# A change to a kernel

A Trainium2 kernel in raw Bass. Each change is traced through the code before it is run; then its result is given, and at the end why.

## The inputs

From the reference program:

~~~python
kernel_name = 'mk_adj_preln_d4_adj_r2_ec4d1a'
~~~

The reference program's inputs, by name, type and shape:

~~~text
x: float32 [8, 1024, 128]
adj: int32 [8, 1024, 1024]
nodemask: float32 [8, 1024]
L0_gnn_weight: float32 [3, 128, 128]
L0_gnn_w_ih: float32 [384, 128]
L0_gnn_w_hh: float32 [384, 128]
L0_gnn_b_ih: float32 [384]
L0_gnn_b_hh: float32 [384]
L1_gnn_Wq: float32 [128, 128]
L1_gnn_Wk: float32 [128, 128]
L1_gnn_Wv: float32 [128, 128]
L1_gnn_Wo: float32 [128, 128]
L1_gnn_bo: float32 [128]
L2_gnn_W: float32 [128, 128]
L2_gnn_a: float32 [256, 1]
L3_gnn_W: float32 [128, 128]
L3_gnn_a: float32 [256, 1]
~~~

## The kernel

This version passes the check below. Parts that the changes do not touch are left out, as marked.

~~~python
from contextlib import ExitStack
import concourse.bass as bass
from concourse import mybir
F32, BF16, I32 = mybir.dt.float32, mybir.dt.bfloat16, mybir.dt.int32
ACT = mybir.ActivationFunctionType
ALU = mybir.AluOpType
P = 128
G, N, D = 8, 1024, 128
T = N // P
HALF = N // 2
TH = T // 2
LAYERS = 3
# ... lines 13 to 28 stand in the diff
        def sem(name):
            return ctx.enter_context(nc.semaphore(name))
        w0_s = sb("w0_s", [P, LAYERS, D])
        wih_s = sb("wih_s", [P, 3 * D])
        whh_s = sb("whh_s", [P, 3 * D])
# ... lines 34 to 52 stand in the diff
        noedge = sb("noedge", [P, T, N], BF16)
        noedge_t = sb("noedge_t", [P, T, N], BF16)
        stage = sb("stage", [P, STAGES, N], I32)
        xs = sb("xs", [P, T, D])
        xn = sb("xn", [P, T, D])
        hT = sb("hT", [P, N])
        stats = sb("stats", [P, T, 6])
        mv = sb("mv", [P, T, 2])
        nt1 = sb("nt1", [P, T]); nt2 = sb("nt2", [P, T]); nt3 = sb("nt3", [P, T])
# ... lines 62 to 72 stand in the diff
        fcol = sb("fcol", [P, T, 2])
        mf2 = sb("mf2", [P, T]); gx = sb("gx", [P, T]); gm = sb("gm", [P, T])
        rinv = sb("rinv", [P, T])
        psum = ctx.enter_context(nc.psum_tensor("banks", [P, 8, HALF], F32))
        def two_banks(k):
# ... lines 78 to 125 stand in the diff
                sp.dma_start(dst, src).then_inc(weights_in, 16)
            for t in range(T):
                if t >= STAGES and t % STAGES == 0:
                    sp.wait_ge(pre_done, t)
                sp.dma_start(stage[:, t % STAGES, :], adj[0, t * P:(t + 1) * P, :]).then_inc(pre_in, 16)
            sp.wait_ge(pre_done, T)
            with sp.Fori(0, G) as g:
# ... lines 133 to 145 stand in the diff
                sp.wait_ge(S["stored"], 16)
# ... lines 147 to 158 stand in the diff
                    pool.wait_ge(stage_in[k], 16 * (n // STAGES + 1))
                    dst = (noedge, noedge_t)[n // T]
                    pool.tensor_scalar(dst[:, t, :], stage[:, k, :], 0.0, NO_EDGE, ALU.is_le, ALU.mult
                                       ).then_inc(stage_used[k], 1)
                pool.sem_inc(resumed, 1)
                pool.wait_ge(graph_done, 4 * (g + 1))
                pool.sem_inc(resumed, 1)
                for s in per_graph:
                    pool.sem_clear(s)
                pool.sem_inc(cleared, 1)
                pool.wait_ge(cleared, g + 1)
                pool.sem_inc(resumed, 1)
        def stage_tiles_done(eng, upto):
            for k in range(STAGES):
                eng.wait_ge(stage_used[k], (upto - k + STAGES - 1) // STAGES)
        @block.vector
        def _(dve):
            v = nc.vector
            dve.wait_ge(weights_in, 16 * len(loads))
            v.tensor_copy(identb_s[:], ident_s[:]).then_inc(consts_ready, 1)
            v.tensor_tensor(brz_s[:], bih_s[:], bhh_s[:], ALU.add).then_inc(consts_ready, 1)
            for t in range(T):
                if t % STAGES == 0:
                    dve.wait_ge(pre_in, 16 * (t + STAGES))
                v.tensor_scalar(edge01[:, t, :], stage[:, t % STAGES, :], 0.0, None, ALU.not_equal).then_inc(pre_done, 1)
            with dve.Fori(0, G) as g:
                links = [0]
                def link(ins):
                    links[0] += 1
                    ins.then_inc(S["chain"], 1)
                    dve.wait_ge(S["chain"], links[0])
                def normalise(k):
                    for t in range(T):
                        last = v.bn_stats(stats[:, t, :], xs[:, t, :])
                    link(last)
                    for t in range(T):
                        last = v.bn_aggr(mv[:, t, :], stats[:, t, :])
                    link(last)
                    link(v.tensor_scalar(nt1[:], mv[:, :, 1], EPS, None, ALU.add))
# ... lines 198 to 207 left out
                    for t in range(T):
                        v.tensor_scalar(xn[:, t, :], xs[:, t, :], mv[:, t, 0:1], y[:, t:t + 1],
                                        ALU.subtract, ALU.mult).then_inc(S["norm_ready"], 1)
                dve.wait_ge(S["x_in"], 32)
                normalise(0)
                for l in range(LAYERS):
                    for h in range(2):
                        c = slice(h * HALF, (h + 1) * HALF)
                        dve.wait_ge(S["m1_ready"], 2 * l + h + 1)
                        v.tensor_tensor(res1[:, c], psum[:, h, :], m1[:, c], ALU.subtract).then_inc(S["res_ready"], 1)
                    for h in range(2):
                        c = slice(h * HALF, (h + 1) * HALF)
                        dve.wait_ge(S["m2_ready"], 2 * l + h + 1)
                        v.tensor_tensor(m3[:, c], res1[:, c], m2[:, c], ALU.subtract).then_inc(S["m3_ready"], 1)
                    for h in range(2):
# ... lines 223 to 228 left out
                        v.tensor_tensor(tT[:, c], psum[:, 2 + h, :], tT[:, c], ALU.add).then_inc(S["t_ready"], 1)
                    for h in range(2):
                        c = slice(h * HALF, (h + 1) * HALF)
                        dve.wait_ge(S["nT_ready"], 2 * l + h + 1)
                        link(v.tensor_tensor(tT[:, c], hT[:, c], nT[:, c], ALU.subtract))
                        dve.wait_ge(S["zT_ready"], 2 * l + h + 1)
                        link(v.tensor_tensor(tT[:, c], tT[:, c], zT[:, c], ALU.mult))
                        v.tensor_tensor(hT[:, c], tT[:, c], nT[:, c], ALU.add).then_inc(S["h_ready"], 1)
                for h in range(2):
                    dve.wait_ge(S["back_ready"], h + 1)
                    o = xs[:, h * TH:(h + 1) * TH, :].rearrange("p t d -> p (t d)")
# ... lines 240 to 281 stand in the diff
                                        ).then_inc(stage_used[n % STAGES], 1)
# ... lines 283 to 294 stand in the diff
                        dve.wait_ge(S["wh_psum"], 2 * k + h + 1)
                        v.tensor_copy(wh[:, h * TH:(h + 1) * TH, 0:D],
# ... lines 297 to 302 stand in the diff
                            dve.wait_ge(S["chain"], links[0] - 1)
                        v.tensor_tensor_reduce(junk[:, t % 2, :], two_banks(5), noedge[:, t, :], 1.0, LOWEST,
                                               ALU.add, ALU.max, mf2[:, t:t + 1]).then_inc(S["chain"], 1)
                        links[0] += 1
                    dve.wait_ge(S["chain"], links[0])
                    dve.wait_ge(S["fcol_saved"], k + 1)
                    link(v.tensor_tensor(gx[:], mf2[:], fcol[:, :, 0], ALU.add))
                    link(v.scalar_tensor_tensor(out=gm[:], in0=gx[:], scalar=SLOPE, in1=gx[:], op0=ALU.mult, op1=ALU.max))
                    v.tensor_tensor(diag.rearrange("p (t n) -> p t n", t=T), ident_s[:, None, :].to_broadcast([P, T, P]),
                                    gm[:, :, None].to_broadcast([P, T, P]), ALU.mult).then_inc(S["diag_ready"], 1)
# ... lines 313 to 319 left out
                    for t in range(T):
# ... lines 321 to 324 left out
                        v.tensor_tensor(y, y, mrow, ALU.subtract).then_inc(S["shifted_ready"], 1)
# ... lines 326 to 341 left out
                    if k == 0:
# ... lines 343 to 345 left out
                        link(v.scalar_tensor_tensor(out=xs_flat, in0=gexp, scalar=-1.0, in1=xs_flat, op0=ALU.add, op1=ALU.add))
                    else:
                        v.scalar_tensor_tensor(out=xs_flat, in0=gup, scalar=0.0, in1=xs_flat, op0=ALU.max, op1=ALU.add
# ... lines 349 to 351 left out
        def _(act):
            a = nc.scalar
            def turn_in(k):
# ... lines 355 to 361 stand in the diff
                    for h in range(2):
                        c = slice(h * HALF, (h + 1) * HALF)
                        act.wait_ge(S["msg_ready"], 2 * l + h + 1)
                        a.copy(m1[:, c], psum[:, h, :]).then_inc(S["m1_ready"], 1)
                    for h in range(2):
                        c = slice(h * HALF, (h + 1) * HALF)
                        act.wait_ge(S["res_ready"], 2 * l + h + 1)
                        a.copy(m2[:, c], res1[:, c]).then_inc(S["m2_ready"], 1)
                    for h in range(2):
                        c = slice(h * HALF, (h + 1) * HALF)
                        act.wait_ge(S["agg_ready"], 2 * l + h + 1)
                        a.copy(aggT[:, c], psum[:, 2 + h, :]).then_inc(S["aggT_ready"], 1)
                    for h in range(2):
                        c = slice(h * HALF, (h + 1) * HALF)
# ... lines 376 to 378 left out
                        a.activation(zT[:, c], psum[:, 6 + h, :], ACT.Sigmoid, bias=brz_s[:, 1:2]).then_inc(S["zT_ready"], 1)
                    for h in range(2):
                        c = slice(h * HALF, (h + 1) * HALF)
# ... lines 382 to 387 stand in the diff
                    for u in range(4 * T):
                        n = 4 * T * hp + u
                        act.wait_ge(S["score_ready"], n + 1)
                        if n >= PROBS:
                            act.wait_ge(S["pv_done"], (n - PROBS) // 4 + 1)
                        a.activation(work[:, n % PROBS, :], psum[:, 4 + n % 3, :], ACT.Exp).then_inc(S["prob_ready"], 1)
# ... lines 394 to 403 stand in the diff
                    for h in range(2):
                        act.wait_ge(S["whT_psum"], 2 * k + h + 1)
# ... lines 406 to 412 stand in the diff
                        if t >= 2:
                            act.wait_ge(S["gprob_ready"], k * T + t - 1)
                        a.activation(workn[:, t % 2, :], two_banks(1 + 2 * (t % 2)), ACT.Identity,
                                     bias=fcol[:, t, 1:2]).then_inc(S["gsum_ready"], 1)
                    add_f2(0)
                    for h in range(2):
                        act.wait_ge(S["mrow_psum"], 2 * k + h + 1)
                        a.copy(mrow[:, h * HALF:(h + 1) * HALF], psum[:, (0, 7)[h], :]).then_inc(S["mrow_ready"], 1)
                    add_f2(1)
                    for t in range(T):
# ... lines 423 to 425 left out
                        a.activation(workn[:, 2 + t % 2, :], workn[:, t % 2, :], ACT.Exp).then_inc(S["gprob_ready"], 1)
# ... lines 427 to 433 left out
        def _(pe):
            mm = nc.tensor.matmul
            def turn_out(k):
                for h in range(2):
                    pe.wait_ge(S["norm_ready"], k * T + (h + 1) * TH)
# ... lines 439 to 445 stand in the diff
                    for h in range(2):
                        if l == 0:
                            pe.wait_ge(S["hT_ready"], h + 1)
                            if h == 0:
                                pe.wait_ge(S["hT_ready"], 2)
                        else:
                            pe.wait_ge(S["h_ready"], 2 * (l - 1) + h + 1)
                        for t in range(TH):
                            last = mm(psum[:, h, t * P:(t + 1) * P], hT[:, (h * TH + t) * P:(h * TH + t + 1) * P],
# ... lines 455 to 460 left out
                    for part, (m, ready) in enumerate(((m1, "m1_ready"), (m2, "m2_ready"), (m3, "m3_ready"))):
                        for s in range(T):
                            if s % TH == 0:
                                pe.wait_ge(S[ready], 2 * l + s // TH + 1)
# ... lines 465 to 473 left out
                    for h in range(2):
                        c = slice(h * HALF, (h + 1) * HALF)
                        pe.wait_ge(S["aggT_ready"], 2 * l + h + 1)
                        mm(psum[:, 4 + h, :], wih_s[:, 0:D], aggT[:, c], start=False, stop=True).then_inc(S["r_ready"], 1)
                        mm(psum[:, 2 + h, :], wih_s[:, 2 * D:3 * D], aggT[:, c], start=True, stop=True).then_inc(S["n_ready"], 1)
                        mm(psum[:, 6 + h, :], wih_s[:, D:2 * D], aggT[:, c], start=False, stop=True).then_inc(S["z_ready"], 1)
                for h in range(2):
                    pe.wait_ge(S["h_ready"], 2 * (LAYERS - 1) + h + 1)
                    for t in range(TH):
                        last = nc.tensor.transpose(psum[:, h, t * P:(t + 1) * P],
                                                   hT[:, (h * TH + t) * P:(h * TH + t + 1) * P], ident_s[:])
                    last.then_inc(S["back_ready"], 1)
# ... lines 486 to 546 stand in the diff
                    if kt == 0 and hp >= 1:
                        pe.wait_ge(S["pair_saved"], hp)
                    for j in range(4):
# ... lines 550 to 578 stand in the diff
                fill(("wo",))
                for k in range(2):
                    turn_out(2 + k)
                    pe.wait_ge(S["hT_ready"], 2 * (3 + k))
                    for h in range(2):
                        mm(psum[:, h, :], gw_s[:, k, :], hT[:, h * HALF:(h + 1) * HALF],
                           start=True, stop=True).then_inc(S["whT_psum"], 1)
                    for h in range(2):
                        for t in range(TH):
                            last = mm(psum[:, 2 + h, t * P:(t + 1) * P], hT[:, (h * TH + t) * P:(h * TH + t + 1) * P],
                                      gw_s[:, k, :], start=True, stop=True)
                        last.then_inc(S["wh_psum"], 1)
                    pe.wait_ge(S["whT_ready"], 2 * (k + 1))
                    for h in range(2):
                        last = mm(psum[:, 5 + h, :], garep_s[:, k, 1, :], whT[:, h * HALF:(h + 1) * HALF], start=True, stop=True)
                    last.then_inc(S["f2_ready"], 1)
                    for t in range(T):
                        last = mm(psum[:, 0, 2 * t:2 * t + 2], whT[:, t * P:(t + 1) * P], ga_s[:, k, :], start=True, stop=True)
                    last.then_inc(S["fcol_ready"], 1)
                    for h in range(2):
                        mm(psum[:, (4, 7)[h], :], garep_s[:, k, 0, :], whT[:, h * HALF:(h + 1) * HALF],
                           start=True, stop=True).then_inc(S["f1_psum"], 1)
                    pe.wait_ge(S["wh_ready"], 2 * (k + 1))
                    pe.wait_ge(S["f1_ready"], 2 * (k + 1))
                    def gat_scores(t):
                        if t >= 2:
                            pe.wait_ge(S["gsum_ready"], k * T + t - 1)
# ... lines 606 to 616 stand in the diff
                    pe.wait_ge(S["diag_ready"], k + 1)
                    pe.wait_ge(S["fcol_saved"], k + 1)
                    for h in range(2):
                        mm(psum[:, (0, 7)[h], :], ones_s[:], diag[:, h * HALF:(h + 1) * HALF],
                           start=True, stop=True).then_inc(S["mrow_psum"], 1)
                    pe.wait_ge(S["mrow_ready"], 2 * (k + 1))
                    for t in range(T):
                        pe.wait_ge(S["gprob_ready"], k * T + t + 1)
                        for i in range(T):
                            last = mm(psum[:, 5 + i // 3, (i % 3) * OW:(i % 3) * OW + D + 1],
                                      workn[:, 2 + t % 2, i * P:(i + 1) * P], wh[:, t, 0:D + 1],
                                      start=(t == 0 and i % 3 == 0), stop=(t == T - 1), skip_group_check=True)
# ... lines 629 to 631 left out
                end_graph(pe, g)
def kernel(x, adj, nodemask, L0_gnn_weight, L0_gnn_w_ih, L0_gnn_w_hh, L0_gnn_b_ih, L0_gnn_b_hh,
           L1_gnn_Wq, L1_gnn_Wk, L1_gnn_Wv, L1_gnn_Wo, L1_gnn_bo, L2_gnn_W, L2_gnn_a, L3_gnn_W, L3_gnn_a):
# ... lines 635 to 644 stand in the diff
        for b in range(2):
            o[:, b, :, b, :HD] = rows
# ... lines 647 to 655 stand in the diff
        "x": x, "adj": adj, "adj_t": adj.transpose(0, 2, 1),
# ... lines 657 to 669 stand in the diff
    for name, a in arrays.items():
        feed["in_" + name] = np.ascontiguousarray(a)
        args.append(nc.dram_tensor("in_" + name, a.shape, mybir.dt.from_np(a.dtype), kind="ExternalInput").ap())
    out = nc.dram_tensor("out", (G, N, D), F32, kind="ExternalOutput").ap()
    build(nc, *args, out)
    return run(nc, [feed], core_ids=[0]).results[0]["out"]
~~~

## The check

Each version is built for the chip and then run in the instruction-level simulator with its race detector on. The run must end, and the outputs must be finite and agree with the reference within bounds. A version can fail by a data race, a semaphore race, a deadlock, NaN or inf, wrong values, a read of memory that it has not written, or a refusal by the build. The simulator fills memory that was never written with NaN and refuses most reads of bytes that still belong to an earlier tile.

## Change 1, to the kernel above

~~~diff
--- before.py
+++ after.py
@@ -13,16 +13,21 @@
 HEADS, HD = 8, 16
 PAIRS = HEADS // 2
 SLOT = 32
+Q_BLOCKS = (0, 0, 1, 0, 2, 1)
+K_BLOCKS = (0, 1, 0, 2, 0, 1)
+ROWS = HD * len(Q_BLOCKS)
+PARTS = 3
 SLOPE = 0.2
 EPS = 1e-5
 NO_EDGE = -float(2 ** 100)
 LOWEST = -3.0e38
 NEWTON = 4
+ROWS_AHEAD = 3
 STAGES = 4
 PROBS = 16
 OW = 132
-def build(nc, x, adj, adj_t, nodemask, w0, wih_t, whh_t, bih, bhh, wq, wk, wv, wo, bo, kbias,
-          gat_w, gat_a, gat_arep, ident, slot_sum, slot_first, out):
+def build(nc, x, adj, adj_t, nodemask, w0, wih_t, whh_t, bih, bhh, wq, wk, wv, wo, bo,
+          gat_w, gat_a, gat_arep, ident, slot_sum, minus_part, out):
     with ExitStack() as ctx:
         def sb(name, shape, dt=F32):
             return ctx.enter_context(nc.sbuf_tensor(name, shape, dt))
@@ -34,19 +39,19 @@
         bih_s = sb("bih_s", [P, 3])
         bhh_s = sb("bhh_s", [P, 3])
         brz_s = sb("brz_s", [P, 3])
-        wq_s = sb("wq_s", [P, PAIRS, P])
-        wk_s = sb("wk_s", [P, PAIRS, P])
+        wq_s = sb("wq_s", [P, D])
+        wk_s = sb("wk_s", [P, D])
         wv_s = sb("wv_s", [P, D])
         wo_s = sb("wo_s", [P, PAIRS, 2, D])
         bo_s = sb("bo_s", [P, D])
-        kbias_s = sb("kbias_s", [P, 1])
         gw_s = sb("gw_s", [P, 2, D])
         ga_s = sb("ga_s", [P, 2, 2])
         garep_s = sb("garep_s", [P, 2, 2, P])
         ident_s = sb("ident_s", [P, P])
         identb_s = sb("identb_s", [P, P], BF16)
         slotsum_s = sb("slotsum_s", [P, P])
-        first_s = sb("first_s", [P, P])
+        minus_s = sb("minus_s", [P, 2])
+        parts_s = sb("parts_s", [P, P], BF16)
         ones_s = sb("ones_s", [P, P])
         mask_s = sb("mask_s", [P, T])
         edge01 = sb("edge01", [P, T, N], BF16)
@@ -62,11 +67,17 @@
         seed = sb("seed", [P, T], I32)
         m1 = sb("m1", [P, N], BF16); m2 = sb("m2", [P, N], BF16); m3 = sb("m3", [P, N], BF16)
         work = sb("work", [P, PROBS, HALF])
-        qk = sb("qk", [P, 2 * PAIRS, N])
+        q_rows = sb("q_rows", [P, HEADS, N], BF16)
+        k_rows = sb("k_rows", [P, HEADS, N], BF16)
+        qp = sb("qp", [P, PARTS, N], BF16)
+        kp = sb("kp", [P, PARTS, N], BF16)
         vp = sb("vp", [P, T, HEADS, SLOT])
-        mpad = sb("mpad", [P, 2, T, P])
+        rowmax = sb("rowmax", [P, PAIRS, 2 * T])
+        maxrest = sb("maxrest", [P, 2, 2 * T])
+        maxpart = sb("maxpart", [P, 2, PARTS * 2 * T], BF16)
+        maxrow = sb("maxrow", [PARTS * 2 * T, 2, P], BF16)
         pvs = sb("pvs", [P, 2, HALF])
-        rl = sb("rl", [P, HALF])
+        rl = sb("rl", [P, 2, HALF])
         ctxn = sb("ctxn", [P, PAIRS, HALF])
         junk = sb("junk", [P, 2, N], BF16)
         wh = sb("wh", [P, T, OW])
@@ -78,48 +89,44 @@
             return psum[:, k:k + 2, :].rearrange("p a b -> p (a b)")
         workn = work[:, :, :].rearrange("p (a b) n -> p a (b n)", b=2)
         res1, aggT, rT, zT, tT, nT = (workn[:, k, :] for k in range(6))
-        qT = qk[:, 0:PAIRS, :]
-        kT = qk[:, PAIRS:2 * PAIRS, :]
-        whT, f1row, mrow, diag = (qk[:, k, :] for k in range(4))
+        whT, mrow, diag = (q_rows[:, 2 * k:2 * k + 2, :].rearrange("p a n -> p (a n)").bitcast(F32) for k in range(3))
+        f1part, f1rest = qp[:, 0, :], workn[:, 4, :]
+        f1row = qp[:, 1, :]
         gup, gmin, gexp = (workn[:, k, :] for k in range(5, 8))
         weights_in = sem("weights_in")
-        consts_ready, vp_zeroed = sem("consts_ready"), sem("vp_zeroed")
+        consts_ready, filled_s = sem("consts_ready"), sem("filled")
         pre_in, pre_done = sem("pre_in"), sem("pre_done")
         graph_done, cleared, resumed = sem("graph_done"), sem("cleared"), sem("resumed")
-        names = ("x_in stored chain norm_ready turned hT_ready noedge_ready edge_ready "
+        names = ("x_in stored chain norm_ready turned hT_ready "
                  "msg_ready m1_ready res_ready m2_ready m3_ready agg_ready aggT_ready hn_ready r_ready "
                  "n_ready z_ready rT_ready zT_ready t_ready nT_ready h_ready back_ready "
-                 "quad_ready quad_free v_psum v_ready score_ready prob_ready pv_done pair_saved "
-                 "whT_psum wh_psum whT_ready wh_ready f2_ready fcol_ready f1_psum f1_ready fcol_saved "
+                 "proj_ready part1_ready rest_ready part2_ready part3_ready rows_in maxpart_ready maxrow_ready "
+                 "slot_ready slot_free v_psum v_ready score_ready prob_ready pv_done pair_saved "
+                 "whT_psum wh_psum whT_ready wh_ready f2_ready fcol_ready f1_psum f1_part1 f1_rest f1_part2 f1_ready fcol_saved "
                  "diag_ready mrow_psum mrow_ready gscore_ready gsum_ready lrelu_ready shifted_ready gprob_ready "
                  "gpv_step gout_ready elu_in elu_out result_ready").split()
         S = {n: sem(n) for n in names}
         stage_in = [sem(f"stage_in{k}") for k in range(STAGES)]
         stage_used = [sem(f"stage_used{k}") for k in range(STAGES)]
-        per_graph = list(S.values()) + stage_in + stage_used
+        max_in = [sem(f"max_in{hp}") for hp in range(PAIRS)]
+        per_graph = list(S.values()) + stage_in + stage_used + max_in
         def end_graph(eng, g):
             eng.drain().then_inc(graph_done, 1)
             eng.wait_ge(cleared, g + 1)
             eng.sem_inc(resumed, 1)
-        quad_order = [("proj", 0), ("proj", 1)] + [("s", 0, t) for t in range(T)] + [("max", 0)]
-        stage_uses = []
+        def row_uses(hp):
+            return [("row", hp, t, a) for t in range(T) for a in range(2)] + [("max", hp)]
+        pair_uses = []
         for hp in range(PAIRS):
-            uses = []
-            if hp + 2 < PAIRS:
-                uses.append(("proj", hp + 2))
-            if hp + 1 < PAIRS:
-                uses += [("s", hp + 1, t) for t in range(T)] + [("max", hp + 1)]
-            if hp >= 1:
-                uses.append(("sum", hp - 1))
-            stage_uses.append(uses)
-            quad_order += uses
-        quad_order += [("sum", PAIRS - 1), ("wo",)]
-        quad_at = {u: n for n, u in enumerate(quad_order)}
+            uses = row_uses(hp + 1) if hp + 1 < PAIRS else []
+            pair_uses.append(uses + ([("sum", hp - 1)] if hp >= 1 else []))
+        slot_order = row_uses(0) + sum(pair_uses, []) + [("sum", PAIRS - 1), ("wo",)]
+        slot_at = {u: n for n, u in enumerate(slot_order)}
         block = ctx.enter_context(nc.Block())
         loads = [(w0_s[:], w0.rearrange("l d e -> d l e")), (wih_s[:], wih_t), (whh_s[:], whh_t),
                  (bih_s[:], bih), (bhh_s[:], bhh), (wq_s[:], wq), (wk_s[:], wk), (wv_s[:], wv), (wo_s[:], wo),
-                 (bo_s[:], bo), (kbias_s[:], kbias), (gw_s[:], gat_w), (ga_s[:], gat_a),
-                 (garep_s[:], gat_arep), (ident_s[:], ident), (slotsum_s[:], slot_sum), (first_s[:], slot_first)]
+                 (bo_s[:], bo), (gw_s[:], gat_w), (ga_s[:], gat_a),
+                 (garep_s[:], gat_arep), (ident_s[:], ident), (slotsum_s[:], slot_sum), (minus_s[:], minus_part)]
         @block.sync
         def _(sp):
             for dst, src in loads:
@@ -133,13 +140,28 @@
                 sp.dma_start(xs[:, :, :], x[bass.ds(g, 1)].rearrange("o (t p) d -> p (o t) d", p=P)).then_inc(S["x_in"], 16)
                 sp.dma_start(mask_s[:, :], nodemask[bass.ds(g, 1)].rearrange("o p t -> p (o t)")).then_inc(S["x_in"], 16)
                 nxt = (g + 1) % G
-                for n in range(3 * T):
-                    k, t = n % STAGES, n % T
-                    if n >= STAGES:
-                        sp.wait_ge(stage_used[k], n // STAGES)
-                    src = (adj[bass.ds(g, 1)], adj_t[bass.ds(g, 1)], adj[bass.ds(nxt, 1)])[n // T]
-                    sp.dma_start(stage[:, k, :], src[:, t * P:(t + 1) * P, :].rearrange("o p n -> (o p) n")
-                                 ).then_inc(stage_in[k], 16)
+                def load(tiles):
+                    for n in tiles:
+                        k, t = n % STAGES, n % T
+                        if n >= STAGES:
+                            sp.wait_ge(stage_used[k], n // STAGES)
+                        src = (adj[bass.ds(g, 1)], adj_t[bass.ds(g, 1)], adj[bass.ds(nxt, 1)])[n // T]
+                        sp.dma_start(stage[:, k, :], src[:, t * P:(t + 1) * P, :].rearrange("o p n -> (o p) n")
+                                     ).then_inc(stage_in[k], 16)
+                load(range(2 * T + STAGES))
+                for part, ready in enumerate(("part1_ready", "part2_ready", "part3_ready")):
+                    for b, (blocks, src, dst) in enumerate(((Q_BLOCKS, qp, q_rows), (K_BLOCKS, kp, k_rows))):
+                        sp.wait_ge(S[ready], b + 1)
+                        for n, p in enumerate(blocks):
+                            if p == part:
+                                sp.dma_start(dst[n * HD:(n + 1) * HD, :, :], src[:, part, :]).then_inc(S["rows_in"], 16)
+                for hp in range(PAIRS):
+                    if hp == 2:
+                        load(range(2 * T + STAGES, 3 * T))
+                    sp.wait_ge(S["maxrow_ready"], hp + 1)
+                    for p in range(PARTS):
+                        sp.dma_start(q_rows[ROWS + p:ROWS + p + 1, 2 * hp:2 * hp + 2, :],
+                                     maxrow[p * 2 * T:(p + 1) * 2 * T, hp % 2, :]).then_inc(max_in[hp], 16)
                 sp.wait_ge(S["result_ready"], 1)
                 sp.dma_start(out[bass.ds(g, 1)].rearrange("o (t p) d -> p (o t) d", p=P), xs[:, :, :]
                              ).then_inc(S["stored"], 16)
@@ -147,12 +169,17 @@
                 end_graph(sp, g)
         @block.gpsimd
         def _(pool):
-            pool.memset(ones_s[:], 1.0).then_inc(consts_ready, 1)
-            pool.memset(vp[:, :, :, :], 0.0).then_inc(vp_zeroed, 1)
-            pool.memset(mpad[:, :, :, :], 0.0).then_inc(consts_ready, 1)
-            pool.memset(wh[:, :, D:OW], 1.0).then_inc(consts_ready, 1)
-            pool.wait_ge(vp_zeroed, 1)
-            pool.memset(vp[:, :, :, HD:HD + 1], 1.0).then_inc(consts_ready, 1)
+            filled = 0
+            for dst, value in ((ones_s[:], 1.0), (vp[:, :, :, :], 0.0), (vp[:, :, :, HD:HD + 1], 1.0),
+                               (k_rows[ROWS:ROWS + SLOT, :, :], -1.0), (wh[:, :, D:OW], 1.0),
+                               (parts_s[:], 0.0), (parts_s[0:PARTS, :], 1.0)):
+                if filled:
+                    pool.wait_ge(filled_s, filled)
+                pool.memset(dst, value).then_inc(filled_s, 1)
+                filled += 1
+            pool.wait_ge(filled_s, filled)
+            pool.sem_inc(consts_ready, 1)
+            pool.wait_ge(pre_done, T)
             with pool.Fori(0, G) as g:
                 for n in range(2 * T):
                     k, t = n % STAGES, n % T
@@ -240,42 +267,55 @@
                     last = v.tensor_tensor(o, psum[:, h, :], o, ALU.add)
                 link(last)
                 normalise(1)
+                for h, (part, bank, scale) in enumerate(((qp, 0, HD ** -0.5), (kp, 2, 1.0))):
+                    dve.wait_ge(S["part1_ready"], h + 1)
+                    v.scalar_tensor_tensor(out=workn[:, h, :], in0=two_banks(bank), scalar=scale, in1=part[:, 0, :],
+                                           op0=ALU.mult, op1=ALU.subtract).then_inc(S["rest_ready"], 1)
+                for h, part in enumerate((qp, kp)):
+                    dve.wait_ge(S["part2_ready"], h + 1)
+                    v.tensor_tensor(part[:, 2, :], workn[:, h, :], part[:, 1, :], ALU.subtract).then_inc(S["part3_ready"], 1)
                 def empty(use):
-                    n, kind = quad_at[use], use[0]
-                    if kind == "proj":
-                        hp = use[1]
-                        dve.wait_ge(S["quad_ready"], 2 * n + 1)
-                        v.tensor_scalar(qT[:, hp, :], two_banks(0), HD ** -0.5, None, ALU.mult).then_inc(S["quad_free"], 1)
-                        dve.wait_ge(S["quad_ready"], 2 * n + 2)
-                        v.tensor_scalar(kT[:, hp, :], two_banks(2), kbias_s[:, 0:1], None, ALU.add).then_inc(S["quad_free"], 1)
-                    elif kind == "s":
-                        _, hp, t = use
-                        for a in range(2):
-                            dve.wait_ge(S["quad_ready"], 2 * n + a + 1)
-                            dve.wait_ge(S["quad_free"], 2 * n + a - 1)
-                            col = SLOT * (2 * a + t // TH) + HD
-                            v.tensor_tensor_reduce(junk[:, a, :], two_banks(2 * a), noedge[:, t, :], 1.0, LOWEST,
-                                                   ALU.add, ALU.max, mpad[:, hp % 2, t, col:col + 1]
-                                                   ).then_inc(S["quad_free"], 1)
+                    n, kind = slot_at[use], use[0]
+                    bank = 2 * (n % 2)
+                    dve.wait_ge(S["slot_ready"], n + 1)
+                    if kind == "row":
+                        _, hp, t, a = use
+                        v.tensor_tensor_reduce(junk[:, n % 2, :], two_banks(bank), noedge[:, t, :], 1.0, LOWEST,
+                                               ALU.add, ALU.max, rowmax[:, hp, a * T + t:a * T + t + 1]
+                                               ).then_inc(S["slot_free"], 1)
                     elif kind == "max":
                         hp = use[1]
-                        for h in range(2):
-                            c = slice(h * HALF, (h + 1) * HALF)
-                            dve.wait_ge(S["quad_ready"], 2 * n + h + 1)
-                            v.tensor_tensor(qT[:, hp, c], psum[:, h, :], qT[:, hp, c], ALU.add).then_inc(S["quad_free"], 1)
+                        if hp >= 2:
+                            dve.wait_ge(max_in[hp - 2], 16 * PARTS)
+                        v.tensor_copy(maxrow[:, hp % 2, :], psum[0:PARTS * 2 * T, bank, :].bitcast(BF16)[:, 0:P]
+                                      ).then_inc(S["slot_free"], 1)
+                        dve.wait_ge(S["slot_free"], n + 1)
+                        dve.sem_inc(S["maxrow_ready"], 1)
                     elif kind == "sum":
                         hp = use[1]
-                        dve.wait_ge(S["quad_ready"], 2 * n + 2)
-                        v.reciprocal(rl[:], psum[:, 0, :]).then_inc(S["quad_free"], 1)
-                        dve.wait_ge(S["quad_free"], 2 * n + 1)
-                        v.tensor_tensor(ctxn[:, hp, :], pvs[:, hp % 2, :], rl[:], ALU.mult).then_inc(S["quad_free"], 1)
-                for use in quad_order[:-2]:
-                    if use == ("s", 1, 0):
-                        pass
-                    if use == ("s", 0, 0):
-                        stage_tiles_done(dve, T)
+                        if hp >= 2:
+                            dve.wait_ge(S["slot_free"], slot_at[("sum", hp - 2)] + 1)
+                        link(v.reciprocal(rl[:, hp % 2, :], psum[:, bank, :]))
+                        v.tensor_tensor(ctxn[:, hp, :], pvs[:, hp % 2, :], rl[:, hp % 2, :], ALU.mult).then_inc(S["slot_free"], 1)
+                    elif kind == "wo":
+                        for h in range(2):
+                            o = xs[:, h * TH:(h + 1) * TH, :].rearrange("p t d -> p (t d)")
+                            last = v.tensor_tensor(o, psum[:, bank + h, :], o, ALU.add)
+                        link(last)
+                def cut_maxima(hp):
+                    c = [maxpart[:, hp % 2, p * 2 * T:(p + 1) * 2 * T] for p in range(PARTS)]
+                    rest = maxrest[:, hp % 2, :]
+                    dve.wait_ge(S["slot_free"], slot_at[("row", hp, T - 1, 1)] + 1)
+                    link(v.tensor_copy(c[0], rowmax[:, hp, :]))
+                    link(v.tensor_tensor(rest, rowmax[:, hp, :], c[0], ALU.subtract))
+                    link(v.tensor_copy(c[1], rest))
+                    v.tensor_tensor(c[2], rest, c[1], ALU.subtract).then_inc(S["maxpart_ready"], 1)
+                stage_tiles_done(dve, T)
+                for use in slot_order[:-2]:
+                    if use[0] == "max":
+                        cut_maxima(use[1])
                     empty(use)
-                    if use[0] == "s" and use[1] == 2:
+                    if use[0] == "row" and use[1] == 2 and use[3]:
                         n = 2 * T + use[2]
                         dve.wait_ge(stage_in[n % STAGES], 16 * (n // STAGES + 1))
                         v.tensor_scalar(edge01[:, use[2], :], stage[:, n % STAGES, :], 0.0, None, ALU.not_equal
@@ -283,12 +323,7 @@
                 xs_flat = xs[:, :, :].rearrange("p t d -> p (t d)")
                 link(v.tensor_tensor(xs[:, :, :], xs[:, :, :], bo_s[:, None, :].to_broadcast([P, T, D]), ALU.add))
                 empty(("sum", PAIRS - 1))
-                n = quad_at[("wo",)]
-                for h in range(2):
-                    dve.wait_ge(S["quad_ready"], 2 * n + h + 1)
-                    o = xs[:, h * TH:(h + 1) * TH, :].rearrange("p t d -> p (t d)")
-                    last = v.tensor_tensor(o, psum[:, h, :], o, ALU.add)
-                link(last)
+                empty(("wo",))
                 for k in range(2):
                     normalise(2 + k)
                     for h in range(2):
@@ -297,6 +332,16 @@
                                       psum[:, 2 + h, :].rearrange("p (t d) -> p t d", d=D)).then_inc(S["wh_ready"], 1)
                     dve.wait_ge(S["fcol_ready"], k + 1)
                     v.tensor_copy(fcol[:, :, :].rearrange("p t c -> p (t c)"), psum[:, 0, 0:2 * T]).then_inc(S["fcol_saved"], 1)
+                    for h in range(2):
+                        c = slice(h * HALF, (h + 1) * HALF)
+                        dve.wait_ge(S["f1_part1"], 2 * k + h + 1)
+                        v.scalar_tensor_tensor(out=f1rest[:, c], in0=f1part[:, c], scalar=minus_s[:, 0:1],
+                                               in1=psum[:, (4, 7)[h], :], op0=ALU.mult, op1=ALU.add).then_inc(S["f1_rest"], 1)
+                    for h in range(2):
+                        c = slice(h * HALF, (h + 1) * HALF)
+                        dve.wait_ge(S["f1_part2"], 2 * k + h + 1)
+                        v.scalar_tensor_tensor(out=f1row[:, c], in0=f1part[:, c], scalar=minus_s[:, 1:2],
+                                               in1=f1rest[:, c], op0=ALU.mult, op1=ALU.add).then_inc(S["f1_ready"], 1)
                     dve.wait_ge(S["f2_ready"], k + 1)
                     for t in range(T):
                         if t >= 2:
@@ -355,7 +400,7 @@
                 for h in range(2):
                     act.wait_ge(S["turned"], 2 * k + h + 1)
                     a.activation(hT[:, h * HALF:(h + 1) * HALF], psum[:, h, :], ACT.Relu).then_inc(S["hT_ready"], 1)
-            act.wait_ge(consts_ready, 6)
+            act.wait_ge(consts_ready, 3)
             with act.Fori(0, G) as g:
                 turn_in(0)
                 for l in range(LAYERS):
@@ -382,6 +427,12 @@
                         act.wait_ge(S["t_ready"], 2 * l + h + 1)
                         a.activation(nT[:, c], tT[:, c], ACT.Tanh, bias=bih_s[:, 2:3]).then_inc(S["nT_ready"], 1)
                 turn_in(1)
+                for part, bank, h, scale in ((qp, 0, 0, HD ** -0.5), (kp, 2, 1, 1.0)):
+                    act.wait_ge(S["proj_ready"], h + 1)
+                    a.activation(part[:, 0, :], two_banks(bank), ACT.Copy, scale=scale).then_inc(S["part1_ready"], 1)
+                for h, part in enumerate((qp, kp)):
+                    act.wait_ge(S["rest_ready"], h + 1)
+                    a.copy(part[:, 1, :], workn[:, h, :]).then_inc(S["part2_ready"], 1)
                 act.wait_ge(S["v_psum"], 2)
                 a.copy(vp[:, :, :, 0:HD], two_banks(4).rearrange("p (t h d) -> p t h d", t=T, h=HEADS)).then_inc(S["v_ready"], 1)
                 for hp in range(PAIRS):
@@ -394,10 +445,10 @@
                         if hp >= 1 and u == 3:
                             act.wait_ge(S["pv_done"], T * hp)
                             if hp >= 3:
-                                act.wait_ge(S["quad_free"], 2 * quad_at[("sum", hp - 3)] + 2)
+                                act.wait_ge(S["slot_free"], slot_at[("sum", hp - 3)] + 1)
                             a.copy(pvs[:, (hp - 1) % 2, :], psum[:, 7, :]).then_inc(S["pair_saved"], 1)
                 act.wait_ge(S["pv_done"], T * PAIRS)
-                act.wait_ge(S["quad_free"], 2 * quad_at[("sum", PAIRS - 3)] + 2)
+                act.wait_ge(S["slot_free"], slot_at[("sum", PAIRS - 3)] + 1)
                 a.copy(pvs[:, (PAIRS - 1) % 2, :], psum[:, 7, :]).then_inc(S["pair_saved"], 1)
                 for k in range(2):
                     turn_in(2 + k)
@@ -406,7 +457,10 @@
                         a.copy(whT[:, h * HALF:(h + 1) * HALF], psum[:, h, :]).then_inc(S["whT_ready"], 1)
                     for h in range(2):
                         act.wait_ge(S["f1_psum"], 2 * k + h + 1)
-                        a.copy(f1row[:, h * HALF:(h + 1) * HALF], psum[:, (4, 7)[h], :]).then_inc(S["f1_ready"], 1)
+                        a.copy(f1part[:, h * HALF:(h + 1) * HALF], psum[:, (4, 7)[h], :]).then_inc(S["f1_part1"], 1)
+                    for h in range(2):
+                        act.wait_ge(S["f1_rest"], 2 * k + h + 1)
+                        a.copy(f1part[:, h * HALF:(h + 1) * HALF], f1rest[:, h * HALF:(h + 1) * HALF]).then_inc(S["f1_part2"], 1)
                     def add_f2(t):
                         act.wait_ge(S["gscore_ready"], k * T + t + 1)
                         act.wait_ge(S["fcol_saved"], k + 1)
@@ -439,7 +493,7 @@
                     for t in range(TH):
                         last = nc.tensor.transpose(psum[:, h, t * P:(t + 1) * P], xn[:, h * TH + t, :], ident_s[:])
                     last.then_inc(S["turned"], 1)
-            pe.wait_ge(consts_ready, 6)
+            pe.wait_ge(consts_ready, 3)
             with pe.Fori(0, G) as g:
                 turn_out(0)
                 for l in range(LAYERS):
@@ -486,61 +540,46 @@
                 turn_out(1)
                 pe.wait_ge(S["hT_ready"], 4)
                 def fill(use):
-                    n, kind = quad_at[use], use[0]
-                    if n:
-                        pe.wait_ge(S["quad_free"], 2 * n)
-                    if kind == "proj":
-                        for b, w in enumerate((wq_s, wk_s)):
-                            for h in range(2):
-                                last = mm(psum[:, 2 * b + h, :], w[:, use[1], :], hT[:, h * HALF:(h + 1) * HALF],
-                                          start=True, stop=True)
-                            last.then_inc(S["quad_ready"], 1)
-                    elif kind == "s":
-                        _, hp, t = use
-                        for j in range(4):
-                            r = slice(SLOT * j, SLOT * (j + 1))
-                            last = mm(psum[:, j, :], qT[r, hp, t * P:(t + 1) * P], kT[r, hp, (j % 2) * HALF:(j % 2 + 1) * HALF],
-                                      start=True, stop=True)
-                            if j % 2:
-                                last.then_inc(S["quad_ready"], 1)
+                    n, kind = slot_at[use], use[0]
+                    bank = 2 * (n % 2)
+                    if n >= 2:
+                        pe.wait_ge(S["slot_free"], n - 1)
+                    if kind == "row":
+                        _, hp, t, a = use
+                        for h in range(2):
+                            last = mm(psum[:, bank + h, :], q_rows[0:ROWS, 2 * hp + a, t * P:(t + 1) * P],
+                                      k_rows[0:ROWS, 2 * hp + a, h * HALF:(h + 1) * HALF], start=True, stop=True)
                     elif kind == "max":
-                        for h in range(2):
-                            for t in range(TH):
-                                last = nc.tensor.transpose(psum[:, h, t * P:(t + 1) * P],
-                                                           mpad[:, use[1] % 2, h * TH + t, :], ident_s[:])
-                            last.then_inc(S["quad_ready"], 1)
+                        pe.wait_ge(S["maxpart_ready"], use[1] + 1)
+                        last = nc.tensor.transpose(psum[0:PARTS * 2 * T, bank, :].bitcast(BF16)[:, 0:P],
+                                                   maxpart[:, use[1] % 2, :], identb_s[:])
                     elif kind == "sum":
-                        hp = use[1]
-                        pe.wait_ge(S["pair_saved"], hp + 1)
-                        for h in range(2):
-                            c = slice(h * HALF // 2, (h + 1) * HALF // 2)
-                            mm(psum[:, 0, c], slotsum_s[:], pvs[:, hp % 2, c], start=True, stop=True).then_inc(S["quad_ready"], 1)
+                        pe.wait_ge(S["pair_saved"], use[1] + 1)
+                        last = mm(psum[:, bank, :], slotsum_s[:], pvs[:, use[1] % 2, :], start=True, stop=True)
                     elif kind == "wo":
+                        pe.wait_ge(S["slot_free"], n)
                         for t in range(T):
                             c = slice(t % TH * P, (t % TH + 1) * P)
                             for hp in range(PAIRS):
-                                last = mm(psum[:, t // TH, c], ctxn[:, hp, c], wo_s[:, hp, t // TH, :],
+                                last = mm(psum[:, bank + t // TH, c], ctxn[:, hp, c], wo_s[:, hp, t // TH, :],
                                           start=(hp == 0), stop=(hp == PAIRS - 1))
-                            if t % TH == TH - 1:
-                                last.then_inc(S["quad_ready"], 1)
+                    last.then_inc(S["slot_ready"], 1)
                 def values():
                     for h in range(2):
                         for t in range(TH):
                             last = mm(psum[:, 4 + h, t * P:(t + 1) * P], hT[:, (h * TH + t) * P:(h * TH + t + 1) * P],
                                       wv_s[:], start=True, stop=True)
                         last.then_inc(S["v_psum"], 1)
-                def scores(hp, us):
-                    for u in us:
-                        n, kt, j = 4 * T * hp + u, u // 4, u % 4
+                def scores(hp, kt):
+                    for j in range(4):
+                        n = 4 * (T * hp + kt) + j
                         if n >= 3:
                             pe.wait_ge(S["prob_ready"], n - 2)
                         mm(psum[:, 4 + n % 3, :], identb_s[:], noedge_t[:, kt, (j % 2) * HALF:(j % 2 + 1) * HALF],
-                           start=True, stop=False, skip_group_check=True)
-                    for u in us:
-                        n, kt, j = 4 * T * hp + u, u // 4, u % 4
-                        r = slice(SLOT * j, SLOT * (j + 1))
-                        mm(psum[:, 4 + n % 3, :], kT[r, hp, kt * P:(kt + 1) * P], qT[r, hp, (j % 2) * HALF:(j % 2 + 1) * HALF],
-                           start=False, stop=True, skip_group_check=True).then_inc(S["score_ready"], 1)
+                           start=True, stop=False)
+                        mm(psum[:, 4 + n % 3, :], k_rows[0:ROWS + PARTS, 2 * hp + j // 2, kt * P:(kt + 1) * P],
+                           q_rows[0:ROWS + PARTS, 2 * hp + j // 2, (j % 2) * HALF:(j % 2 + 1) * HALF],
+                           start=False, stop=True).then_inc(S["score_ready"], 1)
                 def context(hp, kt):
                     n = T * hp + kt
                     pe.wait_ge(S["prob_ready"], 4 * n + 4)
@@ -550,29 +589,30 @@
                         last = mm(psum[SLOT * j:SLOT * (j + 1), 7, :], vp[:, kt, 2 * hp + j // 2, :],
                                   work[:, (4 * n + j) % PROBS, :], start=(kt == 0), stop=(kt == T - 1))
                     last.then_inc(S["pv_done"], 1)
-                fill(("proj", 0))
+                for b, w in enumerate((wq_s, wk_s)):
+                    for h in range(2):
+                        last = mm(psum[:, 2 * b + h, :], w[:], hT[:, h * HALF:(h + 1) * HALF], start=True, stop=True)
+                    last.then_inc(S["proj_ready"], 1)
                 values()
-                fill(("proj", 1))
-                for t in range(T):
-                    fill(("s", 0, t))
-                fill(("max", 0))
+                pe.wait_ge(S["rest_ready"], 2)
+                pe.wait_ge(S["rows_in"], 16 * (len(Q_BLOCKS) + len(K_BLOCKS)))
+                for use in row_uses(0):
+                    fill(use)
                 pe.wait_ge(S["v_ready"], 1)
                 stage_tiles_done(pe, 2 * T)
-                units = 4 * T
                 for hp in range(PAIRS):
-                    uses = list(stage_uses[hp])
-                    pe.wait_ge(S["quad_free"], 2 * quad_at[("max", hp)] + 2)
-                    done_kt = 0
-                    for k, u in enumerate(range(0, units, 3)):
-                        scores(hp, range(u, min(u + 3, units)))
-                        if uses and (uses[0][0] != "sum" or k >= 3):
-                            fill(uses.pop(0))
-                        while 4 * done_kt + 3 < u:
-                            context(hp, done_kt)
-                            done_kt += 1
-                    while done_kt < T:
-                        context(hp, done_kt)
-                        done_kt += 1
+                    uses = list(pair_uses[hp])
+                    while len(uses) > 2 * T + 2 - ROWS_AHEAD:
+                        fill(uses.pop(0))
+                    pe.wait_ge(max_in[hp], 16 * PARTS)
+                    for kt in range(T):
+                        scores(hp, kt)
+                        for _ in range(ROWS_AHEAD):
+                            if uses and (uses[0][0] != "sum" or kt > 2):
+                                fill(uses.pop(0))
+                        if kt:
+                            context(hp, kt - 1)
+                    context(hp, T - 1)
                     for use in uses:
                         fill(use)
                 fill(("sum", PAIRS - 1))
@@ -606,11 +646,10 @@
                         b = 1 + 2 * (t % 2)
                         for h in range(2):
                             mm(psum[:, b + h, :], identb_s[:], noedge_t[:, t, h * HALF:(h + 1) * HALF],
-                               start=True, stop=False, skip_group_check=True)
+                               start=True, stop=False)
                         for h in range(2):
-                            r = slice(SLOT * (2 * (t % 2) + h), SLOT * (2 * (t % 2) + h + 1))
-                            last = mm(psum[:, b + h, :], first_s[r, :], f1row[r, h * HALF:(h + 1) * HALF],
-                                      start=False, stop=True, skip_group_check=True)
+                            last = mm(psum[:, b + h, :], parts_s[:], f1row[:, h * HALF:(h + 1) * HALF],
+                                      start=False, stop=True)
                         last.then_inc(S["gscore_ready"], 1)
                     gat_scores(0)
                     gat_scores(1)
@@ -635,10 +674,8 @@
     import numpy as np
     import concourse.bacc as bacc
     from concourse.bass_utils import run_bass_kernel_spmd as run
-    def pair_columns(w):
-        o = np.zeros((D, PAIRS, 4, SLOT), w.dtype)
-        o[:, :, :, :HD] = np.repeat(w.reshape(D, PAIRS, 2, HD), 2, axis=2)
-        return o.reshape(D, PAIRS, P)
+    def by_row(w):
+        return w.reshape(D, HEADS, HD).transpose(0, 2, 1).reshape(D, D)
     def pair_rows(w):
         o = np.zeros((PAIRS, 2, 2, 2, SLOT, D), w.dtype)
         rows = w.reshape(PAIRS, 2, HD, D)
@@ -647,9 +684,8 @@
         return o.reshape(PAIRS, 2, P, D).transpose(2, 0, 1, 3)
     f32 = np.float32
     row = np.arange(P)
-    kbias = np.where(row % SLOT == HD, -1, 0).astype(f32).reshape(P, 1)
+    minus_part = -np.stack([(row >= 1) & (row < PARTS), row == PARTS - 1], axis=1).astype(f32)
     slot_sum = ((row[:, None] % SLOT == HD) & (row[:, None] // SLOT == row[None, :] // SLOT)).astype(f32)
-    slot_first = np.repeat((row % SLOT == 0).astype(f32)[:, None], P, axis=1)
     x, adj, nodemask = np.asarray(x), np.asarray(adj), np.asarray(nodemask)
     gat_a = [np.asarray(a).reshape(2, D) for a in (L2_gnn_a, L3_gnn_a)]
     arrays = {
@@ -657,13 +693,13 @@
         "nodemask": nodemask.reshape(G, T, P).transpose(0, 2, 1),
         "w0": np.asarray(L0_gnn_weight), "wih_t": np.asarray(L0_gnn_w_ih).T, "whh_t": np.asarray(L0_gnn_w_hh).T,
         "bih": np.asarray(L0_gnn_b_ih).reshape(3, D).T, "bhh": np.asarray(L0_gnn_b_hh).reshape(3, D).T,
-        "wq": pair_columns(np.asarray(L1_gnn_Wq)), "wk": pair_columns(np.asarray(L1_gnn_Wk)),
+        "wq": by_row(np.asarray(L1_gnn_Wq)), "wk": by_row(np.asarray(L1_gnn_Wk)),
         "wv": np.asarray(L1_gnn_Wv), "wo": pair_rows(np.asarray(L1_gnn_Wo)),
-        "bo": np.repeat(np.asarray(L1_gnn_bo)[None, :], P, axis=0), "kbias": kbias,
+        "bo": np.repeat(np.asarray(L1_gnn_bo)[None, :], P, axis=0),
         "gat_w": np.stack([np.asarray(L2_gnn_W), np.asarray(L3_gnn_W)], axis=1),
         "gat_a": np.stack([a.T for a in gat_a], axis=1),
         "gat_arep": np.repeat(np.stack([a.T for a in gat_a], axis=1)[..., None], P, axis=3),
-        "ident": np.eye(P, dtype=f32), "slot_sum": slot_sum, "slot_first": slot_first,
+        "ident": np.eye(P, dtype=f32), "slot_sum": slot_sum, "minus_part": minus_part,
     }
     nc = bacc.Bacc("TRN2", target_bir_lowering=False, num_devices=1)
     feed, args = {}, []
~~~

### Trace

1. Hunks in order.
- Constants: `Q_BLOCKS`, `K_BLOCKS`, `ROWS`=96, `PARTS`=3, `ROWS_AHEAD`=3.
- SBUF: `wq_s`, `wk_s` shrink; `minus_s`, `parts_s`, `q_rows`, `k_rows`, `qp`, `kp`, `rowmax`, `maxrest`, `maxpart`, `maxrow` come; `qk`, `mpad` go; `rl` doubles.
- `whT`, `mrow`, `diag` alias `q_rows`; `f1part`, `f1row` alias `qp`; `f1rest` is `workn[:, 4, :]`.
- Semaphores `slot_ready`, `slot_free`, `max_in[hp]`, `rows_in`, `part*_ready`, `f1_*`; `slot_order` replaces `quad_order`.
- SP: split `load`, row DMAs, maxrow DMAs.
- Pool: chained memsets, one `consts_ready` increment.
- DVE, ACT: bf16 splits, new `empty`, `cut_maxima`, f1 split.
- PE: `fill` on banks 0/1 or 2/3, new `scores`, `gat_scores`; host layouts.

2. Space per partition. Removed: `qk` 32768, `mpad` 8192, `wq_s`/`wk_s` saving 3072, `first_s` 512, `kbias_s` 4, total 44548. Added: `q_rows`/`k_rows` 32768, `qp`/`kp` 12288, `rl` 2048, small tiles about 1350, total about 48450. Growth is about 4 KiB; `tot` is therefore summed: weights 11776, `wo_s` among them; three bf16 masks 49152; `stage` 16384; `xs`, `xn`, `hT` 12288; `m1..m3` 6144; `work` 32768; `vp` 8192; `pvs`, `rl`, `junk` 12288; `ctxn` 8192; `wh` 4224; q/k tiles 45056; small about 3500. That is about 210000 bytes, near 205 KiB. The Trainium skill, "SBUF — State Buffer", gives about 208 KiB (212992) usable.

3. Exact bytes. Weights: 1536×3 (`w0_s`, `wih_s`, `whh_s`) 4608; biases 36; `wq_s`, `wk_s`, `wv_s`, `bo_s` 2048; `wo_s` 4096; `gw_s` 1024; `ga_s` 16; `garep_s` 2048; `ident_s`, `slotsum_s`, `ones_s` 1536; `identb_s`, `parts_s` 512; `minus_s`, `mask_s` 40: 15964, correcting step 2's 11776. Large tiles: 49152+16384+12288+6144+32768+8192+12288+8192+4224+45056 = 194688. Small: `stats` 192, `mv` 64, `nt*` and `seed` 128, `rowmax` 256, `maxrest` 128, `maxpart` 192, `maxrow` 512, `fcol` 64, `mf2`, `gx`, `gm`, `rinv` 128: 1664. Total 212316, about 500 under the usable space of about 212,800. Alignment padding is not printed; sub-32-byte-aligned remainders are few here. It fits, narrowly.

4. `consts_ready`: DVE 2 plus Pool 1 = 3, equal to the waits. `k_rows[96:128]` = -1 and `parts_s` are written before it; DMAs fill only `k_rows` rows 0..95.

5. Splits. `proj_ready` 1, 2 gate the ACT copy of banks 0/1 and 2/3; DVE reads those banks after `part1_ready`. ACT on 2/3 while DVE on 0/1: different banks. PE reuses them after `rest_ready` 2. `rows_in` target: 12 DMAs × 16 = 192, the full count. Each DMA moves 128×1024 elements into 16×8×1024; `by_row` puts partition d·8+head, matching [d, head]. `workn[:,0..1]` is later overwritten by the Exp into `work`, which follows `score_ready`, after `rows_in`, after `part3_ready`. Closed.

6. Slot numbers. Rows of hp0 are 0..15, max0 16; rows1 17..32, max1 33; rows2 34..49, max2 50, sum0 51; rows3 52..67, max3 68, sum1 69; sum2 70, sum3 71, wo 72. Each use gives one `slot_ready` and one `slot_free`, except wo. Does `junk[:, n % 2]` rewrite race after `dve.wait_ge(quad_free)` is removed? DVE waits `slot_ready` ≥ n+1, which PE raises after `slot_free` ≥ n-1, so use n-2 had completed. Ordered through PE.

7. Bank conflict between kinds? Use n writes bank 2(n%2) after use n-2 is freed. For sum, `slot_free` rises on the multiply, after the linked reciprocal. wo: bank 0, waits `slot_free` ≥ 72, all `ctxn` written. `ctxn`, `pvs`: ACT's wait for hp=3 is `slot_free` ≥ 52 (sum0) before rewriting `pvs[:,0]`; the final copy waits 70 (sum1) before `pvs[:,1]`. Correct.

8. Deadlock on `max_in`? hp=0: 17 uses, threshold 15, two filled, then `max_in[0]` needs max0 only. Remaining 15 at three per kt finish at kt=4. hp=1: 18 uses, three filled first; kt 0..4 pop 15, sum0 last at kt=4, needing `pair_saved` 1, given at u=3. DVE during rows2 waits `stage_in` for n=16..23. SP loaded n≤19 early; n=20..23 load at hp==2, after the max1 DMA, each waiting `stage_used[k]` ≥ 5, raised by DVE after row (2,t,1), t=0..3, uses 35..41. PE fills 34..36 before `max_in[1]`, which was issued before that load. No cycle. hp=3: uses = [sum2], popped at kt=3.

9. Early load: n=16..19 wait `stage_used` ≥ 4, Pool's sixteen tiles, independent of attention. `edge01` rewritten after the GRU. `pool.wait_ge(pre_done, T)` is harmless. `stage_tiles_done(pe, 16)` waits for 4 per slot; later DVE increments follow a DMA gated on the same 4.

10. maxrow DMA writes `q_rows[96+p, 2hp:2hp+2]` while PE rows read partitions 0..95: disjoint. `maxrow[hp%2]` rewrite waits `max_in[hp-2]` 48. `maxpart[hp%2]` rewrite in `cut_maxima(hp)`: the transpose of hp-2 was consumed by DVE's own `slot_ready` wait. `c[0]` reads `rowmax` after `slot_free` ≥ 16 for hp0. Order a·8+t maps onto [head, token]. The score adds -(max parts) through the -1 rows. `maxrow_ready` is a sequencer increment after a wait on the copy's completion.

11. Aliases. `whT` over `q_rows` heads 0,1 is written after `whT_psum`, which follows wo. `diag` (heads 4,5) and `mrow` (2,3) are written before their reads. Next graph's scores read rows 0..98, all rewritten by DMA first.

12. f1 chain. ACT writes `f1part`, DVE reads it, ACT rewrites after `f1_rest`; DVE reads `f1rest` again after `f1_part2`. Row 0 keeps f1, so `f1row` rounds to part 1; row 1 holds f−p1, rounding to part 2; row 2 holds f−p1−p2. `parts_s` sums rows 0..2; other rows are finite times zero. `fcol_saved` precedes on DVE. PE's `mrow_psum` write into bank 7 follows `f1_ready`. Suspicion: bank 4 read by DVE against `gat_scores` banks 1/2, 3/4: PE waits `f1_ready` 2(k+1) first. `f1rest` = `workn[:,4]` is apart from `gup..gexp` 5..7; the uses in lines 313–341 are left out. `wh_ready` frees banks 2, 3.

13. Legality. Matmuls with K=96 and 99 start at partition 0. The bf16 transpose writes 128 aligned elements, an even run, which "PSUM — Partial Sum Buffer" allows. Each DVE op takes at most one PSUM tensor. The PSUM `scalar_tensor_tensor` has SBUF inputs at partition 0. `gat_scores` accumulation: `start=True` per bank, one group per bank; dropping `skip_group_check` leaves simple groups. No DMA casts.

14. Weighing. No certain fault appears. Residual risks are the space margin of about 500 bytes and the precision of the six-term bf16 product, which keeps terms to about 2^-16 relative. The riskiest new access is the maxrow DMA into `q_rows`, closed by `pe.wait_ge(max_in[hp], 16 * PARTS)` and `dve.wait_ge(max_in[hp - 2], 16 * PARTS)`. The version is expected to pass.

Verdict before the run: it passes the check (chance of passing: 62 in 100).

### Result

The version passed the check.

## Why change 1 passed

A near version failed with a semaphore race:

~~~text
SemaphoreRace: Pool (I-3104) drains, which waits for semaphore $172  to reach 96, the software DGE's count for the DMAs it queued on it, but the semaphore is at 0 after being decremented or cleared without a dma_reset: on hardware Pool is still waiting (dma_reset the semaphore before clearing it).
~~~

From that version to this one (the hunks that bear on the fault; 3 others are left out):

~~~diff
--- before.py
+++ after.py
@@ -137,7 +137,17 @@
                 sp.dma_start(stage[:, t % STAGES, :], adj[0, t * P:(t + 1) * P, :]).then_inc(pre_in, 16)
             sp.wait_ge(pre_done, T)
-            with sp.Fori(0, 1) as g:
+            with sp.Fori(0, G) as g:
                 sp.dma_start(xs[:, :, :], x[bass.ds(g, 1)].rearrange("o (t p) d -> p (o t) d", p=P)).then_inc(S["x_in"], 16)
                 sp.dma_start(mask_s[:, :], nodemask[bass.ds(g, 1)].rearrange("o p t -> p (o t)")).then_inc(S["x_in"], 16)
+                nxt = (g + 1) % G
+                def load(tiles):
+                    for n in tiles:
+                        k, t = n % STAGES, n % T
+                        if n >= STAGES:
+                            sp.wait_ge(stage_used[k], n // STAGES)
+                        src = (adj[bass.ds(g, 1)], adj_t[bass.ds(g, 1)], adj[bass.ds(nxt, 1)])[n // T]
+                        sp.dma_start(stage[:, k, :], src[:, t * P:(t + 1) * P, :].rearrange("o p n -> (o p) n")
+                                     ).then_inc(stage_in[k], 16)
+                load(range(2 * T + STAGES))
                 for part, ready in enumerate(("part1_ready", "part2_ready", "part3_ready")):
                     for b, (blocks, src, dst) in enumerate(((Q_BLOCKS, qp, q_rows), (K_BLOCKS, kp, k_rows))):
@@ -147,4 +157,6 @@
                                 sp.dma_start(dst[n * HD:(n + 1) * HD, :, :], src[:, part, :]).then_inc(S["rows_in"], 16)
                 for hp in range(PAIRS):
+                    if hp == 2:
+                        load(range(2 * T + STAGES, 3 * T))
                     sp.wait_ge(S["maxrow_ready"], hp + 1)
                     for p in range(PARTS):
@@ -169,22 +181,11 @@
             pool.sem_inc(consts_ready, 1)
             pool.wait_ge(pre_done, T)
-            with pool.Fori(0, 1) as g:
-                nxt = (g + 1) % G
-                def load(n):
-                    src = (adj[bass.ds(g, 1)], adj_t[bass.ds(g, 1)], adj[bass.ds(nxt, 1)])[n // T]
-                    pool.dma_start(stage[:, n % STAGES, :], src[:, n % T * P:(n % T + 1) * P, :].rearrange("o p n -> (o p) n")
-                                   ).then_inc(stage_in[n % STAGES], 16)
-                for n in range(STAGES):
-                    load(n)
-                for n in range(3 * T):
+            with pool.Fori(0, G) as g:
+                for n in range(2 * T):
                     k, t = n % STAGES, n % T
-                    if n < 2 * T:
-                        pool.wait_ge(stage_in[k], 16 * (n // STAGES + 1))
-                        dst = (noedge, noedge_t)[n // T]
-                        pool.tensor_scalar(dst[:, t, :], stage[:, k, :], 0.0, NO_EDGE, ALU.is_le, ALU.mult
-                                           ).then_inc(stage_used[k], 1)
-                    if n + STAGES < 3 * T:
-                        pool.wait_ge(stage_used[k], n // STAGES + 1)
-                        load(n + STAGES)
+                    pool.wait_ge(stage_in[k], 16 * (n // STAGES + 1))
+                    dst = (noedge, noedge_t)[n // T]
+                    pool.tensor_scalar(dst[:, t, :], stage[:, k, :], 0.0, NO_EDGE, ALU.is_le, ALU.mult
+                                       ).then_inc(stage_used[k], 1)
                 pool.sem_inc(resumed, 1)
                 pool.wait_ge(graph_done, 4 * (g + 1))
~~~

Most exposed are the `stage` loads, which this change splits around the new row and `maxrow` DMAs on SP. Tiles n=20..23 wait `stage_used[k]` ≥ 5, which DVE raises only in pair 2's rows; `if hp == 2: load(range(2 * T + STAGES, 3 * T))` places them after the `max_in[1]` DMAs that PE waits for before it fills all but the first three of those rows.

The near version issued these loads with `pool.dma_start(...).then_inc(stage_in[n % STAGES], 16)`. Each slot gets 24/4 = 6 DMAs, 6 × 16 = 96, the count in the message, so `$172` is likely one `stage_in[k]`. `stage_in` is in `per_graph`, so `pool.sem_clear(s)` sets it to 0. The deciding rule comes from the message: a Pool drain waits for the software DGE's count on that semaphore, and a clear without `dma_reset` leaves Pool waiting. The Trainium skill, "DMA: Bandwidth & Descriptors", states that GpSimd DMAs use software descriptor generation and SP DMAs hardware generation. The drain I-3104 is not in the printed code.

The same clear stands in the passing version. There `sp.dma_start(stage[:, k, :], ...)` protects it: Pool's printed block queues no DMA. Behaviour on the chip: not run.

The trace in hindsight. The forecast was right. Steps 8 and 9 hold: the split `load` on SP forms no cycle with `max_in`. No step examined `pool.sem_clear(s)` over `per_graph` against DMA-fed semaphores. Step 8, "needing `pair_saved` 1, given at u=3", holds. Step 2, "weights 11776", is false; the sum is 15964, as step 3 corrected. Step 2's "small about 3500" and its total of about 210000 bytes, near 205 KiB, are false too: step 3's exact count gives 1664 and 212316, about 207.3 KiB. Step 12, "Row 0 keeps f1, so `f1row` rounds to part 1", holds. Step 3's margin of about 500 bytes recounts correctly but rested on a guess about padding and reserved space; step 12 rested on left-out lines for `workn[:, 4, :]`. The pass settles space, and precision within the check's bounds.

To carry over. When DMA loads are rearranged in a loop that clears its semaphores each trip, check which queue issues each DMA: a semaphore fed by `pool.dma_start` and then cleared by `sem_clear` without `dma_reset` was reported as a race at Pool's drain, while the same loads from SP passed the check.
